# A change to a kernel

A Trainium2 kernel in Tile. Each change is traced through the code before it is run; then its result is given, and at the end why.

## The inputs

From the reference program:

~~~python
kernel_name = 'mk_adaln_ffn_d1_seqx_r4_6cd185'
~~~

The reference program's inputs, by name, type and shape:

~~~text
x: float32 [64, 64, 1024]
itok_B_0_15: int32 [64]
L0_cond_weights: float32 [16, 64, 64]
L0_ffn_qweight: int32 [1024, 768]
L0_ffn_weight_scale: float32 [1024, 1]
L0_ffn_weight_zero_point: float32 [1024, 1]
L0_ffn_bias: float32 [1024]
~~~

## The kernel

This version passes the check below.

~~~python
from contextlib import ExitStack
import concourse.bass as bass
import concourse.tile as tile
from concourse import mybir
from concourse.bass import ds, ts
from concourse._compat import with_exitstack
F32 = mybir.dt.float32
FPR = mybir.dt.float32r
F16 = mybir.dt.float16
BF = mybir.dt.bfloat16
I32 = mybir.dt.int32
I16 = mybir.dt.int16
AF = mybir.ActivationFunctionType
ALU = mybir.AluOpType
AX = mybir.AxisListType
QMID = 32.0
SUMS = 2.0**-13
LEAST = 2.0**-100
EXPONENT = 0x7F800000
@with_exitstack
def adaln_ffn(ctx: ExitStack, tc: tile.TileContext, x, cond, cw, qw, ws, wz, bias, out):
    nc = tc.nc
    B, C, T = x.shape
    _, NK, D = cw.shape
    N = qw.shape[1]
    P = 128
    NP = B // 2
    KT = T // P
    LO, HI = slice(0, C), slice(C, P)
    xf = x.rearrange("(i j) c t -> (j c) i t", j=2)
    of = out.rearrange("(i j) c t -> (j c) i t", j=2)
    NG = NP // 2
    PLAIN = 2
    const = ctx.enter_context(tc.tile_pool(name="const", bufs=1))
    xp = ctx.enter_context(tc.tile_pool(name="xp", bufs=5))
    ap = ctx.enter_context(tc.tile_pool(name="ap", bufs=2))
    hp = ctx.enter_context(tc.tile_pool(name="hp", bufs=2))
    sp = ctx.enter_context(tc.tile_pool(name="sp", bufs=4))
    qp = ctx.enter_context(tc.tile_pool(name="qp", bufs=2))
    ps_h = ctx.enter_context(tc.tile_pool(name="ps_h", bufs=1, space=bass.MemoryType.PSUM))
    ps_o = ctx.enter_context(tc.tile_pool(name="ps_o", bufs=2, space=bass.MemoryType.PSUM))
    ps_s = ctx.enter_context(tc.tile_pool(name="ps_s", bufs=2, space=bass.MemoryType.PSUM))
    order = ctx.enter_context(tc.manual_schedule())
    low = ctx.enter_context(nc.allow_low_precision("bounds of magnitudes alone"))
    xts = {}
    def new_x(g):
        xts[g] = xp.tile([P, 2, T], F32, name="xt")
    def load_x(g):
        new_x(g)
        nc.sync.dma_start(xts[g], xf[:, 2 * g : 2 * g + 2, :])
    cb = const.tile([P, B], I32, name="cb")
    nc.sync.dma_start(cb, cond.partition_broadcast(P))
    one = const.tile([P, 2], F32, name="one")
    nc.vector.memset(one, 0.0)
    nc.scalar.activation(one, one, AF.Copy, bias=1.0)
    wbd = const.tile([P, 2 * PLAIN, P], F32, name="wbd")
    nc.gpsimd.memset(wbd, 0.0)
    qrs = {}
    def load_q(kt):
        qrs[kt] = qp.tile([P, N], I32, name="qr", bufs=KT)
        nc.sync.dma_start(qrs[kt], qw[ts(kt, P), :])
    def load_pair(p):
        g, i = divmod(p, 2)
        if i == 0:
            new_x(g)
        nc.sync.dma_start(xts[g][:, i, :], xf[:, p, :])
    def load_wbd(p, eng):
        for j, h in enumerate((LO, HI)):
            e = eng[j]
            k = e.value_load(cb[0:1, 2 * p + j : 2 * p + j + 1], min_val=0, max_val=NK - 1)
            e.dma_start(wbd[h, p, ts(j, D)], cw[:, ds(k, 1), :].rearrange("c o d -> c (o d)"))
    w32 = const.tile([P, NK, D], F32, name="w32")
    zsb = const.tile([P, N], F32, name="zsb")
    scb = const.tile([P, N], F32, name="scb")
    bib = const.tile([P, N], F32, name="bib")
    load_pair(0)
    load_q(0)
    load_wbd(0, (nc.sync, nc.scalar))
    load_pair(1)
    load_wbd(1, (nc.sync, nc.scalar))
    for kt in range(1, KT):
        load_q(kt)
    load_pair(2)
    load_wbd(2, (nc.sync, nc.sync))
    load_pair(3)
    load_wbd(3, (nc.sync, nc.sync))
    nc.sync.dma_start(scb, ws.rearrange("n o -> (n o)").partition_broadcast(P))
    nc.sync.dma_start(zsb, wz.rearrange("n o -> (n o)").partition_broadcast(P))
    for h in (LO, HI):
        nc.sync.dma_start(w32[h], cw)
    nc.sync.dma_start(bib, bias.partition_broadcast(P))
    load_x(2)
    load_x(3)
    ones = const.tile([P, P], BF, name="ones")
    nc.gpsimd.memset(ones, 0.0)
    for h in (LO, HI):
        nc.gpsimd.memset(ones[h, h], SUMS)
    field = const.tile([P, 1], I32, name="field")
    nc.gpsimd.iota(field, pattern=[[1, 1]], base=0, channel_multiplier=1)
    shift = const.tile([P, 1], I32, name="shift")
    nc.vector.tensor_scalar(field, field, 3, None, ALU.bitwise_and)
    nc.vector.tensor_scalar(shift, field, 1, 6, ALU.is_equal, ALU.mult)
    kio = const.tile([P, NK], I32, name="kio")
    nc.gpsimd.iota(kio, pattern=[[1, NK]], base=0, channel_multiplier=0)
    def powers(sums, up, down, pool):
        at_least = pool.tile([P, sums.shape[1]], F32, name="at_least")
        nc.vector.tensor_scalar(at_least, sums, LEAST, None, ALU.max)
        nc.vector.tensor_scalar(
            down.bitcast(I32), at_least.bitcast(I32), EXPONENT, EXPONENT, ALU.bitwise_and, ALU.bitwise_xor
        )
        nc.vector.tensor_scalar(up.bitcast(I32), at_least.bitcast(I32), EXPONENT, None, ALU.bitwise_and)
    qT = const.tile([P, KT, N], FPR, name="qT")
    qis = {}
    def unpack(kt):
        qis[kt] = qp.tile([P, N], I32, name="qi", bufs=3)
        nc.vector.tensor_scalar(qis[kt], qrs[kt], shift[:, 0:1], 63, ALU.arith_shift_right, ALU.bitwise_and)
    def centre(kt, eng):
        if eng is nc.scalar:
            nc.scalar.activation(qT[:, kt, :], qis[kt], AF.Copy, bias=-QMID)
        else:
            nc.vector.tensor_scalar(qT[:, kt, :], qis[kt], -QMID, None, ALU.add)
    tab = const.tile([P, NK, 2, D], F16, name="tab")
    wup_of = {}
    def weights_1():
        wl1 = const.tile([P, NK], BF, name="wl1")
        nc.vector.tensor_reduce(wl1, w32, AX.X, ALU.add, apply_absolute_value=True)
        wup_of[0] = wl1
    def weights_bounds():
        pw = ps_s.tile([P, NK], F32, name="pw", tag="s")
        nc.tensor.matmul(pw, lhsT=ones, rhs=wup_of[0], start=True, stop=True)
        wup_of[0] = pw
    def weights_2():
        wup = const.tile([P, NK], F32, name="wup")
        wdn = const.tile([P, NK], F32, name="wdn")
        powers(wup_of[0], wup, wdn, const)
        wsc = const.tile([P, NK, D], F32, name="wsc")
        nc.vector.tensor_tensor(wsc, w32, wdn.unsqueeze(2).to_broadcast([P, NK, D]), ALU.mult)
        nc.scalar.copy(tab[:, :, 0, :], wsc)
        wup_of[0], wup_of[1] = wup, wsc
    def weights_low():
        nc.vector.tensor_tensor(tab[:, :, 1, :], wup_of[1], tab[:, :, 0, :], ALU.subtract)
    cp = const.tile([P, NP], I32, name="cp")
    wupb = const.tile([P, NP], F32, name="wupb")
    hot = const.tile([P, NP, NK], F32, name="hot")
    def weights_4():
        cbv = cb.rearrange("p (i j) -> p i j", j=2)
        for j, h in enumerate((LO, HI)):
            nc.vector.tensor_copy(cp[h], cbv[h, :, j])
        nc.vector.tensor_tensor(
            hot, cp.unsqueeze(2).to_broadcast([P, NP, NK]), kio.unsqueeze(1).to_broadcast([P, NP, NK]), ALU.is_equal
        )
    def weights_3():
        nc.vector.tensor_tensor(hot, hot, wup_of[0].unsqueeze(1).to_broadcast([P, NP, NK]), ALU.mult)
        nc.vector.tensor_reduce(wupb, hot, AX.X, ALU.add)
    wsts = {}
    def select(g):
        for p in (2 * g, 2 * g + 1):
            wst = sp.tile([P, 2, 2, D], F16, name="wst")
            for j in range(2):
                k = nc.gpsimd.value_load(cb[0:1, 2 * p + j : 2 * p + j + 1], min_val=0, max_val=NK - 1)
                nc.gpsimd.tensor_copy(wst[:, :, j, :], tab[:, ds(k, 1), :, :].rearrange("p o a d -> p (o a) d"))
            wsts[p] = wst
    st = {g: {"u": one} for g in range(PLAIN)}
    def magnitudes(g, i):
        if i == 0:
            st[g] = {
                "l1": sp.tile([P, 2], BF, name="l1"),
                "xs": sp.tile([P, 2], F32, name="xs"),
                "hf": ap.tile([P, 2, T], F16, name="hf", bufs=1),
                "lf": ap.tile([P, 2, T], F16, name="lf"),
                "xa": ap.tile([P, 2, 2, T], F16, name="xa"),
            }
        junk = ap.tile([P, T], BF, name="junk", bufs=1)
        nc.scalar.activation(junk, xts[g][:, i, :], AF.Abs, accum_out=st[g]["l1"][:, i : i + 1])
    def bounds(g, sl=slice(0, 2)):
        pl = ps_s.tile([P, 2], F32, name="pl", tag="s")
        nc.tensor.matmul(pl[:, sl], lhsT=ones, rhs=st[g]["l1"][:, sl], start=True, stop=True)
        st[g]["pl"] = pl
    def scales(g, sl=slice(0, 2)):
        if "up" not in st[g]:
            st[g]["up"] = sp.tile([P, 2], F32, name="up")
            st[g]["down"] = sp.tile([P, 2], F32, name="down")
            st[g]["u"] = sp.tile([P, 2], F32, name="u")
        powers(st[g]["pl"][:, sl], st[g]["up"][:, sl], st[g]["down"][:, sl], sp)
    def unscales(g):
        nc.vector.scalar_tensor_tensor(
            st[g]["u"], st[g]["up"], 0.25, wupb[:, 2 * g : 2 * g + 2], ALU.mult, ALU.mult
        )
    def split(g, i):
        xt, down, hf, lf = xts[g][:, i, :], st[g]["down"][:, i : i + 1], st[g]["hf"][:, i, :], st[g]["lf"][:, i, :]
        nc.scalar.activation(hf, xt, AF.Copy, scale=down, accum_out=st[g]["xs"][:, i : i + 1])
        nc.vector.scalar_tensor_tensor(lf, xt, down, hf, ALU.mult, ALU.subtract)
    def stack_low(g, sl=slice(0, 2)):
        lf, xa = st[g]["lf"], st[g]["xa"]
        nc.sync.dma_start(xa[HI, sl, 0, :], lf[LO, sl, :])
        nc.sync.dma_start(xa[LO, sl, 1, :], lf[HI, sl, :])
    def stack_high(g, sl=slice(0, 2)):
        hf, xa = st[g]["hf"], st[g]["xa"]
        nc.scalar.copy(xa[LO, sl, 0, :], hf[LO, sl, :])
        nc.scalar.copy(xa[HI, sl, 1, :], hf[HI, sl, :])
    def split_sums(g):
        xs = st[g]["xs"]
        xh = sp.tile([P, 2, 2], F16, name="xh")
        for j, (h, o) in enumerate(((LO, HI), (HI, LO))):
            nc.scalar.copy(xh[h, :, j], xs[h, :])
            nc.vector.tensor_tensor(xh[o, :, j], xs[h, :], xh[h, :, j], ALU.subtract)
        st[g]["xh"] = xh
    hs_of = {}
    def feature_sums(g):
        xh = st[g]["xh"]
        pu = ps_s.tile([P, 2, 2], F32, name="pu", tag="s")
        for i in range(2):
            for a in range(2):
                nc.tensor.matmul(
                    pu[:, i, :],
                    lhsT=wsts[2 * g + i][:, a].rearrange("p j d -> p (j d)"),
                    rhs=xh[:, i, :],
                    start=(a == 0),
                    stop=(a == 1),
                )
        st[g]["pu"] = pu
    def unscale_sums(g):
        hs = sp.tile([P, 2], F32, name="hs")
        for j, h in enumerate((LO, HI)):
            nc.vector.tensor_tensor(hs[h, :], st[g]["pu"][h, :, j], st[g]["u"][h, :], ALU.mult)
        hs_of[g] = hs
    def plain_sums(g, i):
        if i == 0:
            st[g]["xs"] = sp.tile([P, 2], F32, name="xs")
        junk = ap.tile([P, T], BF, name="junk", bufs=1)
        nc.scalar.activation(junk, xts[g][:, i, :], AF.Copy, accum_out=st[g]["xs"][:, i : i + 1])
    def plain_feature_sums(g):
        pu = ps_s.tile([P, 2], F32, name="pu0", tag="s")
        for i in range(2):
            nc.tensor.matmul(
                pu[:, i : i + 1], lhsT=wbd[:, 2 * g + i, :], rhs=st[g]["xs"][:, i : i + 1], start=True, stop=True
            )
        st[g]["pu"] = pu
    def plain_unscale_sums(g):
        hs = sp.tile([P, 2], F32, name="hs")
        nc.vector.tensor_copy(hs, st[g]["pu"])
        hs_of[g] = hs
    hs_pair = {}
    def stage1_products(p):
        g, i = divmod(p, 2)
        pool, tag = (ps_o, "po") if p == 1 else (ps_h, "ph")
        ph = pool.tile([P, KT, 2, D], F32, name="ph", tag=tag)
        pf = ph.rearrange("p k j d -> p k (j d)")
        for kt in range(KT):
            if g < PLAIN:
                nc.tensor.matmul(pf[:, kt, :], lhsT=xts[g][:, i, ts(kt, P)], rhs=wbd[:, p, :], start=True, stop=True)
                continue
            for j in range(2):
                for a in range(2):
                    nc.tensor.matmul(
                        ph[:, kt, j, :],
                        lhsT=st[g]["xa"][:, i, j, ts(kt, P)],
                        rhs=wsts[p][:, a, j, :],
                        start=(a == 0),
                        stop=(a == 1),
                    )
        return pf
    def stage1_high(p, pf):
        hh = hp.tile([P, KT, P], FPR, name="hh")
        nc.scalar.copy(hh, pf)
        hs_pair[p] = [pf, hh]
    def stage1_low(p):
        pf, hh = hs_pair[p]
        hl = hp.tile([P, KT, P], FPR, name="hl")
        nc.vector.tensor_tensor(hl, pf, hh.bitcast(F32), ALU.subtract)
        hs_pair[p] = (hh, hl)
    def stage1(p):
        stage1_high(p, stage1_products(p))
        stage1_low(p)
    def add_bias(p):
        g, i = divmod(p, 2)
        xt = xts[g]
        nc.gpsimd.tensor_tensor(xt[:, i, :], xt[:, i, :], bib, ALU.add)
    def add_zero_point(p):
        g, i = divmod(p, 2)
        xt = xts[g]
        nc.vector.scalar_tensor_tensor(xt[:, i, :], zsb, hs_of[g][:, i : i + 1], xt[:, i, :], ALU.mult, ALU.add)
    pos = {}
    def stage2(p, nh, cols=None, po=None):
        if po is None and p not in pos:
            pos[p] = ps_o.tile([P, N], F32, name="po", tag="po")
        po = pos[p] if po is None else po
        cols = ts(nh, 512) if cols is None else cols
        at = cols if po.shape[1] == N else slice(0, po.shape[1])
        for kt in range(KT):
            for k in range(2):
                nc.tensor.matmul(
                    po[:, at],
                    lhsT=hs_pair[p][k][:, kt, :],
                    rhs=qT[:, kt, cols],
                    start=(kt == 0 and k == 0),
                    stop=(kt == KT - 1 and k == 1),
                )
    def stage2_tiles(p, kts):
        if p not in pos:
            pos[p] = ps_o.tile([P, N], F32, name="po", tag="po")
        for kt in kts:
            for k in range(2):
                for nh in range(2):
                    nc.tensor.matmul(
                        pos[p][:, ts(nh, 512)],
                        lhsT=hs_pair[p][k][:, kt, :],
                        rhs=qT[:, kt, ts(nh, 512)],
                        start=(kt == 0 and k == 0),
                        stop=(kt == KT - 1 and k == 1),
                    )
    def scale_out(p, cols=slice(0, N), po=None):
        g, i = divmod(p, 2)
        po = pos[p][:, cols] if po is None else po
        nc.vector.scalar_tensor_tensor(po, po, st[g]["u"][:, i : i + 1], scb[:, cols], ALU.mult, ALU.mult)
    def add_out(p, cols=slice(0, N), po=None):
        g, i = divmod(p, 2)
        xt = xts[g]
        po = pos[p][:, cols] if po is None else po
        nc.vector.tensor_tensor(xt[:, i, cols], po, xt[:, i, cols], ALU.add)
        nc.sync.dma_start(of[:, p, cols], xt[:, i, cols])
    def finish(p):
        scale_out(p)
        add_out(p)
    pc = ps_s.tile([P, P], F32, name="pc", tag="s")
    for _ in range(40):
        nc.tensor.matmul(pc, lhsT=ones, rhs=ones, start=True, stop=True)
    unpack(0)
    centre(0, nc.scalar)
    ph0 = stage1_products(0)
    ph1 = stage1_products(1)
    stage1_high(0, ph0)
    stage1_low(0)
    unpack(1)
    centre(1, nc.vector)
    stage1_high(1, ph1)
    stage1_low(1)
    stage2_tiles(0, range(0, 2))
    unpack(2)
    centre(2, nc.scalar)
    unpack(3)
    centre(3, nc.scalar)
    stage2_tiles(1, range(0, 2))
    stage2_tiles(0, range(2, 4))
    unpack(4)
    centre(4, nc.scalar)
    unpack(5)
    centre(5, nc.scalar)
    stage2_tiles(1, range(2, 4))
    stage2_tiles(0, range(4, 6))
    unpack(6)
    centre(6, nc.scalar)
    unpack(7)
    centre(7, nc.vector)
    stage2_tiles(0, range(6, 8))
    plain_sums(0, 0)
    plain_sums(0, 1)
    plain_feature_sums(0)
    plain_unscale_sums(0)
    ph2 = stage1_products(2)
    stage2_tiles(1, range(4, 8))
    weights_4()
    stage1_high(2, ph2)
    stage1_low(2)
    scale_out(0)
    nc.vector.tensor_scalar(zsb, zsb, -1.0, QMID, ALU.mult, ALU.add)
    nc.vector.tensor_tensor(zsb, zsb, scb, ALU.mult)
    add_zero_point(0)
    plain_sums(1, 0)
    plain_sums(1, 1)
    add_bias(0)
    add_bias(1)
    add_out(0)
    plain_feature_sums(1)
    ph3 = stage1_products(3)
    scale_out(1)
    stage1_high(3, ph3)
    add_zero_point(1)
    add_out(1)
    stage1_low(3)
    weights_1()
    weights_bounds()
    weights_2()
    weights_3()
    weights_low()
    magnitudes(2, 0)
    magnitudes(2, 1)
    select(2)
    bounds(2)
    stage2(2, 0)
    stage2(2, 1)
    scales(2)
    plain_unscale_sums(1)
    add_bias(2)
    add_bias(3)
    unscales(2)
    split(2, 0)
    split(2, 1)
    stack_low(2)
    add_zero_point(2)
    add_zero_point(3)
    load_x(4)
    stack_high(2)
    split_sums(2)
    magnitudes(3, 0)
    magnitudes(3, 1)
    add_bias(4)
    add_bias(5)
    select(3)
    stage2(3, 0)
    ph4 = stage1_products(4)
    feature_sums(2)
    bounds(3)
    stage2(3, 1)
    scale_out(2)
    stage1_high(4, ph4)
    add_out(2)
    stage1_low(4)
    scales(3)
    unscales(3)
    unscale_sums(2)
    split(3, 0)
    split(3, 1)
    stack_low(3)
    add_zero_point(4)
    def first_half(g):
        p = 2 * g
        ph = stage1_products(p + 1)
        scale_out(p - 1)
        stage1_high(p + 1, ph)
        add_out(p - 1)
        stage1_low(p + 1)
        if g + 3 < NG:
            load_x(g + 3)
        if g + 1 < NG:
            stack_high(g + 1)
            split_sums(g + 1)
        if g + 2 < NG:
            magnitudes(g + 2, 0)
            magnitudes(g + 2, 1)
        add_zero_point(p + 1)
        if g + 1 < NG:
            add_bias(p + 2)
            add_bias(p + 3)
        if g + 2 < NG:
            select(g + 2)
        stage2(p, 0)
        stage2(p, 1)
    def second_half(g):
        p = 2 * g + 1
        if g + 1 < NG:
            ph = stage1_products(p + 1)
            if g + 2 < NG:
                bounds(g + 2)
            feature_sums(g + 1)
        scale_out(p - 1)
        if g + 2 < NG:
            scales(g + 2)
            unscales(g + 2)
        if g + 1 < NG:
            unscale_sums(g + 1)
            stage1_high(p + 1, ph)
        add_out(p - 1)
        if g + 1 < NG:
            stage1_low(p + 1)
        if g + 2 < NG:
            split(g + 2, 0)
            split(g + 2, 1)
            stack_low(g + 2)
        if g + 1 < NG:
            add_zero_point(p + 1)
            stage2(p, 0)
            stage2(p, 1)
            return
        parts = ((slice(0, 512), ps_o, "po"), (slice(512, 768), ps_h, "ph"), (slice(768, N), ps_o, "po"))
        for cols, pool, tag in parts:
            po = pool.tile([P, cols.stop - cols.start], F32, name="pe", tag=tag)
            stage2(p, None, cols, po)
            scale_out(p, cols, po)
            add_out(p, cols, po)
    for g in range(2, NG):
        first_half(g)
        second_half(g)
_WORDS = [0, 0, 1, 2]
_LAYOUTS = {
    "x": lambda a: a,
    "itok_B_0_15": lambda a: a,
    "L0_cond_weights": lambda a: a.transpose(1, 0, 2),
    "L0_ffn_qweight": lambda a: a.reshape(len(a), -1, 3)[:, :, _WORDS].reshape(len(a), -1).T,
    "L0_ffn_weight_scale": lambda a: a,
    "L0_ffn_weight_zero_point": lambda a: a,
    "L0_ffn_bias": lambda a: a,
}
_OUTS = [((64, 64, 1024), "float32")]
def kernel(**inputs):
    import numpy as _np
    import concourse.bacc as _bacc
    import concourse.tile as _tile
    from concourse import mybir as _mybir
    from concourse.bass_utils import run_bass_kernel_spmd as _run
    nc = _bacc.Bacc("TRN2", target_bir_lowering=False, num_devices=1)
    arrays, args = {}, []
    for name, layout in _LAYOUTS.items():
        a = _np.ascontiguousarray(layout(_np.asarray(inputs[name])))
        arrays[f"in_{name}_dram"] = a
        args.append(nc.dram_tensor(f"in_{name}_dram", a.shape, _mybir.dt.from_np(a.dtype), kind="ExternalInput").ap())
    for i, (shape, dtype) in enumerate(_OUTS):
        dt = _mybir.dt.from_np(_np.dtype(dtype))
        args.append(nc.dram_tensor(f"out_{i}_dram", shape, dt, kind="ExternalOutput").ap())
    with _tile.TileContext(nc) as tc:
        adaln_ffn(tc, *args)
    r = _run(nc, [arrays], core_ids=[0])
    got = tuple(r.results[0][f"out_{i}_dram"] for i in range(len(_OUTS)))
    return got[0]
~~~

## The check

Each version is built for the chip and then run in the instruction-level simulator with its race detector on. The run must end, and the outputs must be finite and agree with the reference within bounds. A version can fail by a data race, a semaphore race, a deadlock, NaN or inf, wrong values, a read of memory that it has not written, or a refusal by the build. The simulator fills memory that was never written with NaN and refuses most reads of bytes that still belong to an earlier tile. Tile gives a tile its slot at its first write; tiles of one tag take their slots in the order in which the code first writes them, while other ready work may be reordered; a deadlock over slots is found when the kernel is built.

## Change 1, to the kernel above

~~~diff
--- before.py
+++ after.py
@@ -31,6 +31,7 @@
     of = out.rearrange("(i j) c t -> (j c) i t", j=2)
     NG = NP // 2
     PLAIN = 2
+    WARM = 36
     const = ctx.enter_context(tc.tile_pool(name="const", bufs=1))
     xp = ctx.enter_context(tc.tile_pool(name="xp", bufs=5))
     ap = ctx.enter_context(tc.tile_pool(name="ap", bufs=2))
@@ -56,9 +57,10 @@
     wbd = const.tile([P, 2 * PLAIN, P], F32, name="wbd")
     nc.gpsimd.memset(wbd, 0.0)
     qrs = {}
-    def load_q(kt):
-        qrs[kt] = qp.tile([P, N], I32, name="qr", bufs=KT)
-        nc.sync.dma_start(qrs[kt], qw[ts(kt, P), :])
+    def load_q(kt, cols=slice(0, N)):
+        if kt not in qrs:
+            qrs[kt] = qp.tile([P, N], I32, name="qr", bufs=KT)
+        nc.sync.dma_start(qrs[kt][:, cols], qw[ts(kt, P), cols])
     def load_pair(p):
         g, i = divmod(p, 2)
         if i == 0:
@@ -73,23 +75,28 @@
     zsb = const.tile([P, N], F32, name="zsb")
     scb = const.tile([P, N], F32, name="scb")
     bib = const.tile([P, N], F32, name="bib")
+    halves = (slice(0, N // 2), slice(N // 2, N))
     load_pair(0)
-    load_q(0)
+    load_q(0, halves[0])
     load_wbd(0, (nc.sync, nc.scalar))
+    load_q(0, halves[1])
     load_pair(1)
     load_wbd(1, (nc.sync, nc.scalar))
-    for kt in range(1, KT):
+    load_q(1, halves[0])
+    load_q(1, halves[1])
+    for kt in range(2, KT):
         load_q(kt)
     load_pair(2)
     load_wbd(2, (nc.sync, nc.sync))
+    nc.sync.dma_start(scb, ws.rearrange("n o -> (n o)").partition_broadcast(P))
     load_pair(3)
     load_wbd(3, (nc.sync, nc.sync))
-    nc.sync.dma_start(scb, ws.rearrange("n o -> (n o)").partition_broadcast(P))
-    nc.sync.dma_start(zsb, wz.rearrange("n o -> (n o)").partition_broadcast(P))
     for h in (LO, HI):
         nc.sync.dma_start(w32[h], cw)
+    load_pair(4)
+    load_pair(5)
+    nc.sync.dma_start(zsb, wz.rearrange("n o -> (n o)").partition_broadcast(P))
     nc.sync.dma_start(bib, bias.partition_broadcast(P))
-    load_x(2)
     load_x(3)
     ones = const.tile([P, P], BF, name="ones")
     nc.gpsimd.memset(ones, 0.0)
@@ -111,14 +118,17 @@
         nc.vector.tensor_scalar(up.bitcast(I32), at_least.bitcast(I32), EXPONENT, None, ALU.bitwise_and)
     qT = const.tile([P, KT, N], FPR, name="qT")
     qis = {}
-    def unpack(kt):
-        qis[kt] = qp.tile([P, N], I32, name="qi", bufs=3)
-        nc.vector.tensor_scalar(qis[kt], qrs[kt], shift[:, 0:1], 63, ALU.arith_shift_right, ALU.bitwise_and)
-    def centre(kt, eng):
+    def unpack(kt, cols=slice(0, N)):
+        if kt not in qis:
+            qis[kt] = qp.tile([P, N], I32, name="qi", bufs=3)
+        nc.vector.tensor_scalar(
+            qis[kt][:, cols], qrs[kt][:, cols], shift[:, 0:1], 63, ALU.arith_shift_right, ALU.bitwise_and
+        )
+    def centre(kt, eng, cols=slice(0, N)):
         if eng is nc.scalar:
-            nc.scalar.activation(qT[:, kt, :], qis[kt], AF.Copy, bias=-QMID)
+            nc.scalar.activation(qT[:, kt, cols], qis[kt][:, cols], AF.Copy, bias=-QMID)
         else:
-            nc.vector.tensor_scalar(qT[:, kt, :], qis[kt], -QMID, None, ALU.add)
+            nc.vector.tensor_scalar(qT[:, kt, cols], qis[kt][:, cols], -QMID, None, ALU.add)
     tab = const.tile([P, NK, 2, D], F16, name="tab")
     wup_of = {}
     def weights_1():
@@ -186,10 +196,26 @@
         nc.vector.scalar_tensor_tensor(
             st[g]["u"], st[g]["up"], 0.25, wupb[:, 2 * g : 2 * g + 2], ALU.mult, ALU.mult
         )
+    def split_1(g, i):
+        nc.scalar.activation(
+            st[g]["hf"][:, i, :],
+            xts[g][:, i, :],
+            AF.Copy,
+            scale=st[g]["down"][:, i : i + 1],
+            accum_out=st[g]["xs"][:, i : i + 1],
+        )
+    def split_2(g, i):
+        nc.vector.scalar_tensor_tensor(
+            st[g]["lf"][:, i, :],
+            xts[g][:, i, :],
+            st[g]["down"][:, i : i + 1],
+            st[g]["hf"][:, i, :],
+            ALU.mult,
+            ALU.subtract,
+        )
     def split(g, i):
-        xt, down, hf, lf = xts[g][:, i, :], st[g]["down"][:, i : i + 1], st[g]["hf"][:, i, :], st[g]["lf"][:, i, :]
-        nc.scalar.activation(hf, xt, AF.Copy, scale=down, accum_out=st[g]["xs"][:, i : i + 1])
-        nc.vector.scalar_tensor_tensor(lf, xt, down, hf, ALU.mult, ALU.subtract)
+        split_1(g, i)
+        split_2(g, i)
     def stack_low(g, sl=slice(0, 2)):
         lf, xa = st[g]["lf"], st[g]["xa"]
         nc.sync.dma_start(xa[HI, sl, 0, :], lf[LO, sl, :])
@@ -246,6 +272,13 @@
         pool, tag = (ps_o, "po") if p == 1 else (ps_h, "ph")
         ph = pool.tile([P, KT, 2, D], F32, name="ph", tag=tag)
         pf = ph.rearrange("p k j d -> p k (j d)")
+        if p == 0:
+            for j, h in enumerate((LO, HI)):
+                for kt in range(KT):
+                    nc.tensor.matmul(
+                        ph[:, kt, j, :], lhsT=xts[g][h, i, ts(kt, P)], rhs=wbd[h, p, ts(j, D)], start=True, stop=True
+                    )
+            return pf
         for kt in range(KT):
             if g < PLAIN:
                 nc.tensor.matmul(pf[:, kt, :], lhsT=xts[g][:, i, ts(kt, P)], rhs=wbd[:, p, :], start=True, stop=True)
@@ -296,12 +329,12 @@
                     start=(kt == 0 and k == 0),
                     stop=(kt == KT - 1 and k == 1),
                 )
-    def stage2_tiles(p, kts):
+    def stage2_tiles(p, kts, ks=range(2), nhs=range(2)):
         if p not in pos:
             pos[p] = ps_o.tile([P, N], F32, name="po", tag="po")
         for kt in kts:
-            for k in range(2):
-                for nh in range(2):
+            for k in ks:
+                for nh in nhs:
                     nc.tensor.matmul(
                         pos[p][:, ts(nh, 512)],
                         lhsT=hs_pair[p][k][:, kt, :],
@@ -319,11 +352,14 @@
         po = pos[p][:, cols] if po is None else po
         nc.vector.tensor_tensor(xt[:, i, cols], po, xt[:, i, cols], ALU.add)
         nc.sync.dma_start(of[:, p, cols], xt[:, i, cols])
-    def finish(p):
-        scale_out(p)
-        add_out(p)
+    def accumulate(p):
+        g, i = divmod(p, 2)
+        nc.vector.tensor_tensor(xts[g][:, i, :], pos[p], xts[g][:, i, :], ALU.add)
+    def store(p):
+        g, i = divmod(p, 2)
+        nc.sync.dma_start(of[:, p, :], xts[g][:, i, :])
     pc = ps_s.tile([P, P], F32, name="pc", tag="s")
-    for _ in range(40):
+    for _ in range(WARM):
         nc.tensor.matmul(pc, lhsT=ones, rhs=ones, start=True, stop=True)
     unpack(0)
     centre(0, nc.scalar)
@@ -331,82 +367,88 @@
     ph1 = stage1_products(1)
     stage1_high(0, ph0)
     stage1_low(0)
-    unpack(1)
-    centre(1, nc.vector)
+    unpack(1, halves[0])
+    unpack(1, halves[1])
     stage1_high(1, ph1)
+    centre(1, nc.scalar, halves[0])
+    centre(1, nc.scalar, halves[1])
     stage1_low(1)
-    stage2_tiles(0, range(0, 2))
+    stage2_tiles(0, [0])
+    stage2_tiles(1, [0], [0])
+    stage2_tiles(0, [1], range(2), [0])
+    stage2_tiles(1, [1], [0], [0])
+    stage2_tiles(0, [1], range(2), [1])
+    stage2_tiles(1, [1], [0], [1])
+    stage2_tiles(1, [0], [1])
+    stage2_tiles(1, [1], [1])
     unpack(2)
     centre(2, nc.scalar)
     unpack(3)
     centre(3, nc.scalar)
-    stage2_tiles(1, range(0, 2))
-    stage2_tiles(0, range(2, 4))
-    unpack(4)
-    centre(4, nc.scalar)
-    unpack(5)
-    centre(5, nc.scalar)
-    stage2_tiles(1, range(2, 4))
-    stage2_tiles(0, range(4, 6))
-    unpack(6)
-    centre(6, nc.scalar)
-    unpack(7)
-    centre(7, nc.vector)
-    stage2_tiles(0, range(6, 8))
+    stage2_tiles(0, [2])
+    stage2_tiles(1, [2])
+    stage2_tiles(0, [3])
+    stage2_tiles(1, [3])
+    for kt in range(4, KT):
+        unpack(kt)
+        centre(kt, nc.scalar)
+        stage2_tiles(0, [kt])
+    weights_4()
     plain_sums(0, 0)
     plain_sums(0, 1)
+    ph2 = stage1_products(2)
+    stage2_tiles(1, range(4, 8))
+    scale_out(0)
+    accumulate(0)
+    stage1_high(2, ph2)
+    stage1_low(2)
+    plain_sums(1, 0)
+    plain_sums(1, 1)
+    weights_1()
+    weights_bounds()
+    stage2(2, 0)
+    magnitudes(2, 0)
+    magnitudes(2, 1)
+    bounds(2)
+    ph3 = stage1_products(3)
     plain_feature_sums(0)
     plain_unscale_sums(0)
-    ph2 = stage1_products(2)
-    stage2_tiles(1, range(4, 8))
-    weights_4()
-    stage1_high(2, ph2)
-    stage1_low(2)
-    scale_out(0)
+    plain_feature_sums(1)
+    plain_unscale_sums(1)
+    stage2(2, 1)
+    scale_out(1)
+    accumulate(1)
+    weights_2()
+    scales(2)
+    split_1(2, 0)
+    weights_low()
+    split_2(2, 0)
+    stage1_high(3, ph3)
+    stage1_low(3)
+    stack_low(2, slice(0, 1))
+    split_1(2, 1)
+    split_2(2, 1)
+    stack_low(2, slice(1, 2))
+    stack_high(2)
+    split_sums(2)
+    select(2)
+    add_bias(0)
+    add_bias(1)
+    add_bias(2)
+    add_bias(3)
+    select(3)
+    magnitudes(3, 0)
+    magnitudes(3, 1)
     nc.vector.tensor_scalar(zsb, zsb, -1.0, QMID, ALU.mult, ALU.add)
     nc.vector.tensor_tensor(zsb, zsb, scb, ALU.mult)
+    weights_3()
+    unscales(2)
+    add_zero_point(2)
     add_zero_point(0)
-    plain_sums(1, 0)
-    plain_sums(1, 1)
-    add_bias(0)
-    add_bias(1)
-    add_out(0)
-    plain_feature_sums(1)
-    ph3 = stage1_products(3)
-    scale_out(1)
-    stage1_high(3, ph3)
+    store(0)
     add_zero_point(1)
-    add_out(1)
-    stage1_low(3)
-    weights_1()
-    weights_bounds()
-    weights_2()
-    weights_3()
-    weights_low()
-    magnitudes(2, 0)
-    magnitudes(2, 1)
-    select(2)
-    bounds(2)
-    stage2(2, 0)
-    stage2(2, 1)
-    scales(2)
-    plain_unscale_sums(1)
-    add_bias(2)
-    add_bias(3)
-    unscales(2)
-    split(2, 0)
-    split(2, 1)
-    stack_low(2)
-    add_zero_point(2)
-    add_zero_point(3)
+    store(1)
     load_x(4)
-    stack_high(2)
-    split_sums(2)
-    magnitudes(3, 0)
-    magnitudes(3, 1)
-    add_bias(4)
-    add_bias(5)
-    select(3)
     stage2(3, 0)
     ph4 = stage1_products(4)
     feature_sums(2)
@@ -419,9 +461,12 @@
     scales(3)
     unscales(3)
     unscale_sums(2)
+    add_bias(4)
+    add_bias(5)
     split(3, 0)
     split(3, 1)
     stack_low(3)
+    add_zero_point(3)
     add_zero_point(4)
     def first_half(g):
         p = 2 * g
~~~

### Trace

1. Hunks in diff order.
- `WARM = 36`: count of warm-up matmuls into `pc`.
- `load_q(kt, cols)`: column halves of one `qr` tile.
- Load section: `halves`; q tiles 0 and 1 in two DMAs; `scb` earlier, `zsb` later; `load_x(2)` becomes `load_pair(4)`, `load_pair(5)`.
- `unpack`/`centre` take `cols` on `qi` and `qT`.
- `split` becomes `split_1` (ScalarE) and `split_2` (VectorE).
- `stage1_products(0)`: K=64 halves, LO then HI, into `ph` (two banks).
- `stage2_tiles` takes `ks`, `nhs`.
- `finish` goes; `accumulate` and `store` come.
- Main sequence: everything between `stage1_low(0)` and `stage2(3, 0)` is reordered, touching tags "s", "po", "ph", "hh", "hl", "xs", "wst" and others.
- `add_bias(4)`, `add_bias(5)`, `add_zero_point(3)` move to after `unscale_sums(2)` and `stack_low(3)`.

2. Loads. Is every column of `qr` 0 and 1 written before use? `halves` are 0:512 and 512:1024, both loaded; `unpack(0)` reads both. `load_pair(4)` gives `divmod(4,2)=(2,0)`, so `new_x(2)`; `load_pair(5)` fills i=1. `xp` has 5 slots for g=0..4, and `load_x(5)` comes in `first_half(2)`, after `store(0)` and `store(1)`. Closed.

3. Unpack halves. `qi` has 3 buffers; kt=3 takes kt=0's, whose reader `centre(0)` is earlier. For kt=1 both halves are unpacked before either is centred, and every later kt is whole. Closed.

4. K=64 products for p=0. Are the operands aligned? `xts[0][h,0,ts(kt,P)]` and `wbd[h,0,ts(j,D)]` both start at partition 0 or 64, and the output covers 128 partitions by 64 columns. The LO rows of `wbd` are nonzero only in columns 0:64 and HI only in 64:128, so the omitted products are zeros. Each is a single `start=True, stop=True` matmul, so clearing bits harms no sum.

5. Row tiles and banks. The Trainium skill's PSUM page warns that TensorE writes from different row tiles into one bank × quadrant can collide. `ph` has 8×128 fp32, so kt 0..3 lie in bank 0 and kt 4..7 in bank 1. Last LO write is kt=7 in bank 1; first HI write is kt=0 in bank 0. The same bank is touched again only four matmuls later: LO kt=3 to HI kt=0, and LO kt=7 to HI kt=4. Nothing but queue order separates them. That leaves a possible, not certain, conflict; it remains open.

6. Stage 2 flags. For p=1: kt0 k0 on both nh (start), kt1 k0 nh0, kt1 k0 nh1, kt0 k1, kt1 k1, then kt2, kt3, and 4..7. Each (kt,k,nh) appears once, the start is first in each bank and the stop (kt7,k1) last. For p=0: kt0 whole, kt1 nh0, kt1 nh1, then 2..7. Each nh is its own 2 KiB bank. Closed.

7. Tag "po", two slots. `ph1` takes one, `pos[0]` the other, `pos[1]` takes `ph1`'s after `stage1_low(1)`. `pos[2]` is first written at `stage2(2, 0)`; `pos[0]`'s last reader is `accumulate(0)`, earlier. `pos[3]` at `stage2(3, 0)` follows `accumulate(1)`. Tag "ph": `ph2` after `stage1_low(0)`, `ph3` after `stage1_low(2)`, `ph4` after `stage1_low(3)`. Closed.

8. `hh`/`hl`, two slots. Pair 2 takes pair 0's after `stage2_tiles(0, [7])`; pair 3 takes pair 1's after `stage2_tiles(1, range(4, 8))`; `hh` of 4 takes pair 2's after `stage2(2, 1)`. Closed.

9. Tag "s", two slots. First writes in the new order:
- `pc` (warm-up, no reader)
- `pw` (`weights_bounds`)
- `pl` (`bounds(2)`)
- `pu0` (`plain_feature_sums(0)`)
- `pu0` (`plain_feature_sums(1)`)

Readers in the new order, all on VectorE: `plain_unscale_sums(0)` reads the first `pu0`; `plain_unscale_sums(1)` reads the second; `weights_2()` → `powers(wup_of[0], ...)` reads `pw`; `scales(2)` reads `pl`.
When the first `pu0` wants a slot, is one free? `pc` is finished and its slot was reused by `pw` or `pl`. Both `pw` and `pl` are live, because their readers come later. No slot is free.

10. Can the slot come free later? Freeing `pw` needs the `at_least` instruction of `weights_2` on VectorE. In written order VectorE must first run `plain_unscale_sums(0)`, `nc.vector.tensor_copy(hs, st[g]["pu"])`, which needs the `pu0` matmul, which needs the slot. The cycle is `pu0` matmul → slot of `pw` or `pl` → `powers` → `tensor_copy(hs, pu0)` → `pu0` matmul.
There is a second edge: `scale_out(1)` and `accumulate(1)` are also ahead of `weights_2`. They need only `pos[1]`, so they add nothing to the cycle.

11. Could the scheduler lift `powers` ahead of the blocked copy? The kernel opens `tc.manual_schedule()`, held in `order`, which by its name keeps the written order; its body is not printed. If ready work could be lifted, `powers` would run since `pw` is written, and the cycle would vanish. So the finding rests on that name.

12. Does the same rule admit the version before? There the order is `pc`, `pu0`(0) and its reader, `pu0`(1), `pw` and its reader `weights_2`, then `pl` and `scales(2)`, and only afterwards `plain_unscale_sums(1)`. At `pl`, one slot is `pu0`(1) and the other is `pw`, already read. At most two were live, so that order fits two slots in written order. The new order holds three.

13. Remaining moves. `accumulate(0)` overwrites `xts[0]` i=0 after `plain_sums(0, 0)` and the products; the bias and zero-point additions follow, then `store`. `scale_out(0)` and `scale_out(1)` use `one` and the early-loaded `scb`. `add_zero_point(2)` needs `hs_of[1]`, set by `plain_unscale_sums(1)`. `split_1(2, *)` reads `xts[2]` before `add_bias(4)`. `select(2)` follows `weights_low()`. `unscales(2)` follows `weights_3()`, before `unscale_sums(2)`. `add_zero_point(3)` comes before pair 3's `add_out`. `wst` has four buffers for pairs 4..7. None fails.

14. Weighing. The slot cycle on tag "s" holds on every in-order schedule and is met when the kernel is built, before any run. The row-tile sharing of step 5 is only possible and would need the run. Forecast: the build finds a deadlock at the first write of `pu0` for group 0, with `pw` and `pl` holding both slots. The doubt is whether the manual schedule might still reorder ready VectorE work.

Verdict before the run: it deadlocks (chance of passing: 10 in 100).

### Result

The version deadlocked.

~~~text
DeadlockException: Deadlock detected!
Tile pu0_457 (needed by I-458, InstMatmult from kernel.py::261) is waiting for a slot of tag 's' of pool 'ps_s' (bufs=2); all of that tag's slots are held by pl_446, pw_418.
If the tiles on a line above must be live at the same time, raise bufs= for their tag or give some of them another tag.
  line 555, in kernel: with _tile.TileContext(nc) as tc:
~~~

## Trying a fix

Step 9 found it and step 10 closed the cycle: `pu0_457`, group 0's sum, waits for a slot of `s` held by `pl_446` and `pw_418`. `ps_s` cannot grow: all eight PSUM banks are allotted. Writing `pl` after both `pu0` copies leaves two live tiles.

~~~diff
--- before.py
+++ after.py
@@ -410,5 +410,4 @@
     magnitudes(2, 0)
     magnitudes(2, 1)
-    bounds(2)
     ph3 = stage1_products(3)
     plain_feature_sums(0)
@@ -416,4 +415,5 @@
     plain_feature_sums(1)
     plain_unscale_sums(1)
+    bounds(2)
     stage2(2, 1)
     scale_out(1)
~~~

With `pw` in one slot, the two `pu0` tiles and then `pl` pass through the other, each after an earlier VectorE copy. `weights_2` and `scales(2)` then free both before `feature_sums(2)` and `bounds(3)`. `l1` is ready before `bounds(2)`, and `scales(2)` still follows it. The remaining risk is a fault the deadlock hid, chiefly the bank sharing between row tiles in step 5; the other tags fit by recount, so a pass is likely. Chance of passing: 86 in 100.

The patched version failed with a data race.

~~~text
PsumBankConflict: PSUM bank conflict (core 0): PE WRITE(ph_265) and the earlier PE WRITE(ph_265) both use PSUM bank 0, partitions 0-31, and nothing orders them: the earlier instruction is PE instruction #76 and engine PE is only synchronized with PE instructions through #0. PSUM collision: two Tensor Engine matmuls from different row tiles (stationary operands at SBUF partitions 0 and 64, tiling mode 64x128) write the same PSUM bank quadrant (partitions 0-127 and 0-127) without ordering. The PE array runs different row tiles of one tiling mode concurrently; on trn2 this is NRT error 1004 (PSUM_COLLISION) at 4 or more fp32 columns per matmul and silently wrong sums at 1-2 columns. Order the two with a semaphore wait, or put them on different banks. (neuron-cc's scheduler fences such pairs, in a pass concourse does not run; Tile serializes the accesses to each PSUM bank.)
[cut]
~~~

### A second try, on top of the first

The slot deadlock no longer shows: the first cause held, and the run reaches a fault it hid, the one step 5 left open. The `p == 0` loops of change 1 send LO products from SBUF partition 0, then HI products from partition 64, into one `ph`. Bank 0 holds `kt` 0 to 3 of both, bank 1 the rest. The message has both writes of `ph_265` in bank 0, the earlier being PE instruction #76, PE synchronized only through #0; its end is cut. Queue order does not separate row tiles. A repair needs a wait or separate banks. One half holds 8 × 64 × 4 = 2048 bytes, exactly a bank, so putting `j` outside `kt` suffices and keeps the split; evacuation then goes by half. No other printed matmul uses half the partitions.

~~~diff
--- before.py
+++ after.py
@@ -271,13 +271,14 @@
         g, i = divmod(p, 2)
         pool, tag = (ps_o, "po") if p == 1 else (ps_h, "ph")
-        ph = pool.tile([P, KT, 2, D], F32, name="ph", tag=tag)
-        pf = ph.rearrange("p k j d -> p k (j d)")
         if p == 0:
+            ph = pool.tile([P, 2, KT, D], F32, name="ph", tag=tag)
             for j, h in enumerate((LO, HI)):
                 for kt in range(KT):
                     nc.tensor.matmul(
-                        ph[:, kt, j, :], lhsT=xts[g][h, i, ts(kt, P)], rhs=wbd[h, p, ts(j, D)], start=True, stop=True
+                        ph[:, j, kt, :], lhsT=xts[g][h, i, ts(kt, P)], rhs=wbd[h, p, ts(j, D)], start=True, stop=True
                     )
-            return pf
+            return ph
+        ph = pool.tile([P, KT, 2, D], F32, name="ph", tag=tag)
+        pf = ph.rearrange("p k j d -> p k (j d)")
         for kt in range(KT):
             if g < PLAIN:
@@ -296,10 +297,19 @@
     def stage1_high(p, pf):
         hh = hp.tile([P, KT, P], FPR, name="hh")
-        nc.scalar.copy(hh, pf)
+        if p == 0:
+            for j in range(2):
+                nc.scalar.copy(hh[:, :, ts(j, D)], pf[:, j, :, :])
+        else:
+            nc.scalar.copy(hh, pf)
         hs_pair[p] = [pf, hh]
     def stage1_low(p):
         pf, hh = hs_pair[p]
         hl = hp.tile([P, KT, P], FPR, name="hl")
-        nc.vector.tensor_tensor(hl, pf, hh.bitcast(F32), ALU.subtract)
+        if p == 0:
+            for j in range(2):
+                cols = ts(j, D)
+                nc.vector.tensor_tensor(hl[:, :, cols], pf[:, j, :, :], hh[:, :, cols].bitcast(F32), ALU.subtract)
+        else:
+            nc.vector.tensor_tensor(hl, pf, hh.bitcast(F32), ALU.subtract)
         hs_pair[p] = (hh, hl)
     def stage1(p):
~~~

Each row tile now writes a bank of its own, so no two writes from different row tiles share a bank. The tile keeps its 4096 bytes and its tag, and the copies restore the column order that stage 2 reads, so values and slot order stay. New risks are the sliced `bitcast` and the doubled evacuation instructions, both on plain strided operands. A third hidden fault is possible, but the recount found none, so a pass is likely. Chance of passing: 86 in 100.

The patched version passed the check.

The pass confirms both patches together: the slot order clears the build, and a bank per row tile removes the conflict while keeping the K=64 split; the patched version was not run on a chip. It gives up the earlier `bounds(2)` and evacuates pair 0 with two instructions per engine instead of one. In the first try, "each after an earlier VectorE copy" is wrong for the first `pu0`: besides `pw`, only `pc` was written before it, and `pc` has no reader, so a slot is free without a copy. "A repair needs a wait or separate banks" is too narrow: products over all 128 partitions, as before the change, would also do.

## Why change 1 failed

Slots: a tile needs one of the tag's `bufs` at its first write, and with each engine's written order kept, a reader that stands on its engine behind an instruction waiting for that write cannot release one. The count comes from `bufs=2`; the kept order is read from the name `tc.manual_schedule()`, whose body is not printed, and agrees with the deadlock. Before the change at most two tiles of "s" were live at any first write.

Banks: matmuls from different row tiles of one tiling mode may run at once, and two of them that write one bank × quadrant need an order stronger than the queue's. The Trainium skill's PSUM page leaves that synchronization to software, and Tile adds none between two TensorE accesses to one bank of one tile. Before the change, each product for `p == 0` used all 128 partitions, so no two row tiles met.

On a chip. The build stops while the instructions are being ordered, so no program exists and nothing reaches a chip.

The trace in hindsight. The forecast was right, by the real cause: steps 9 and 10 decided it.

Step 5 is false in a count: "only four matmuls later". LO kt=3 is the fourth product and HI kt=0 the ninth, so the bank is touched again five matmuls later, with four between; LO kt=7 to HI kt=4 is the same.

Step 5 also called the row-tile conflict "possible, not certain" and left it open. The first try's run settles it for the check: once the build got through, the race was reported.

Step 10 says that `scale_out(1)` and `accumulate(1)` "need only `pos[1]`"; they also read `one`, `scb` and `xts[0]`, none of which waits on the cycle, so its conclusion stands.

Step 11 rested on the name of `manual_schedule`; the result settles that no reordering rescued this build.

To carry over. When a change moves calls under a manual schedule, list for each tag the first writes and last reads in the new written order, and compare the tiles live at each first write with `bufs`. Check especially a tile whose reader now stands below another tile's write and read. When a change splits a matmul over partition halves, let no two row tiles write one bank × quadrant unless a wait or an explicit drain orders them; a build failure can hide that fault.
